# Resizing the group of edge tiles gathered in two halves, and its late share

A Trainium2 kernel in raw Bass, reviewed for correctness before it was run.

## The reference

~~~python
import numpy as np
import jax
import jax.numpy as jnp
def _softmax(x, axis=-1):
    return jax.nn.softmax(x, axis=axis)
def _gelu(x):
    return jax.nn.gelu(x, approximate=True)
def _silu(x):
    return jax.nn.silu(x)
def _sigmoid(x):
    return jax.nn.sigmoid(x)
def _layernorm(x, axis=-1, eps=1e-05):
    m = jnp.mean(x, axis=axis, keepdims=True)
    v = jnp.var(x, axis=axis, keepdims=True)
    return (x - m) / jnp.sqrt(v + eps)
def _scatter_add(tgt, idx, src, axis=0):
    return tgt.at[idx].add(src)
def _segment_sum(src, seg, n):
    return jax.ops.segment_sum(src, seg, n)
kernel_name = 'mk_gnn_preln_d1_gnn_r32_7f1e64'
def setup_inputs(seed: int=0):
    np.random.seed(seed)
    _w = jnp.asarray
    def _rec_inputs():
        import jax
        import jax.numpy as jnp
        _gk = jax.random.key(seed)
        x = -0.0003929 + 0.9999 * jax.random.normal(jax.random.fold_in(_gk, 1), (512, 1024), jnp.float32)
        _s = jax.random.randint(jax.random.fold_in(_gk, 2), (4096,), 0, 512, jnp.int32)
        _d = jax.random.randint(jax.random.fold_in(_gk, 3), (4096,), 0, 512, jnp.int32)
        _loop = jnp.arange(512, dtype=jnp.int32)
        src = jnp.concatenate([_s, _d, _loop])
        dst = jnp.concatenate([_d, _s, _loop])
        _o = jnp.argsort(dst, stable=True)
        src = src[_o]
        dst = dst[_o]
        return (x, src, dst)
    x, src, dst = _rec_inputs()
    def _L0_gnn_setup():
        import jax, jax.numpy as jnp
        import numpy as np
        NH, NO = (128, 384)
        N = NH + NO
        E_HH, E_OO, E_HO = (256, 1280, 512)
        E = E_HH + E_OO + E_HO
        D = 1024
        key = jax.random.key(seed)
        ks = jax.random.split(key, 12)
        w = lambda k, s: jax.random.normal(k, s, jnp.float32) * 0.02
        return {'n_f': jax.random.normal(ks[0], (N, D), jnp.float32), 'W_hh': w(ks[1], (2 * D, D)), 'b_hh': jnp.zeros((D,), jnp.float32), 'W_oo': w(ks[2], (2 * D, D)), 'b_oo': jnp.zeros((D,), jnp.float32), 'W_ho': w(ks[3], (2 * D, D)), 'b_ho': jnp.zeros((D,), jnp.float32), 'W_a': w(ks[4], (D, 1)), 'b_a': jnp.zeros((1,), jnp.float32), 'W_hn': w(ks[5], (2 * D, D)), 'b_hn': jnp.zeros((D,), jnp.float32), 'W_on': w(ks[6], (2 * D, D)), 'b_on': jnp.zeros((D,), jnp.float32), 'edge_src': jax.random.randint(ks[7], (E,), 0, N, jnp.int32), 'edge_dst': jax.random.randint(ks[8], (E,), 0, N, jnp.int32)}
    _L0_gnn_all = _L0_gnn_setup()
    _L0_gnn_in = {k: v for k, v in _L0_gnn_all.items() if k in ('W_hh', 'b_hh', 'W_oo', 'b_oo', 'W_ho', 'b_ho', 'W_a', 'b_a', 'W_hn', 'b_hn', 'W_on', 'b_on')}
    del _L0_gnn_all
    return {'x': x, 'src': src, 'dst': dst, 'L0_gnn_W_hh': _L0_gnn_in['W_hh'], 'L0_gnn_b_hh': _L0_gnn_in['b_hh'], 'L0_gnn_W_oo': _L0_gnn_in['W_oo'], 'L0_gnn_b_oo': _L0_gnn_in['b_oo'], 'L0_gnn_W_ho': _L0_gnn_in['W_ho'], 'L0_gnn_b_ho': _L0_gnn_in['b_ho'], 'L0_gnn_W_a': _L0_gnn_in['W_a'], 'L0_gnn_b_a': _L0_gnn_in['b_a'], 'L0_gnn_W_hn': _L0_gnn_in['W_hn'], 'L0_gnn_b_hn': _L0_gnn_in['b_hn'], 'L0_gnn_W_on': _L0_gnn_in['W_on'], 'L0_gnn_b_on': _L0_gnn_in['b_on']}
def reference(x, src, dst, L0_gnn_W_hh, L0_gnn_b_hh, L0_gnn_W_oo, L0_gnn_b_oo, L0_gnn_W_ho, L0_gnn_b_ho, L0_gnn_W_a, L0_gnn_b_a, L0_gnn_W_hn, L0_gnn_b_hn, L0_gnn_W_on, L0_gnn_b_on):
    import jax
    import jax.numpy as jnp
    def _L0_gnn_ref(n_f, W_hh, b_hh, W_oo, b_oo, W_ho, b_ho, W_a, b_a, W_hn, b_hn, W_on, b_on, edge_src, edge_dst):
        import jax, jax.numpy as jnp
        import numpy as np
        NH, NO = (128, 384)
        N = NH + NO
        E_HH, E_OO, E_HO = (256, 1280, 512)
        E = E_HH + E_OO + E_HO
        D = 1024
        feat = jnp.concatenate([n_f[edge_src], n_f[edge_dst]], axis=1)
        e_hh = jax.nn.relu(feat[:E_HH] @ W_hh + b_hh)
        e_oo = jax.nn.relu(feat[E_HH:E_HH + E_OO] @ W_oo + b_oo)
        e_ho = jax.nn.relu(feat[E_HH + E_OO:] @ W_ho + b_ho)
        e_f = jnp.concatenate([e_hh, e_oo, e_ho], axis=0)
        logit = (e_f @ W_a + b_a)[:, 0]
        m = jax.lax.stop_gradient(jax.ops.segment_max(logit, edge_dst, num_segments=N))
        ex = jnp.exp(logit - m[edge_dst])
        den = jax.ops.segment_sum(ex, edge_dst, num_segments=N)
        alpha = ex / den[edge_dst]
        z_f = jax.ops.segment_sum(alpha[:, None] * n_f[edge_src], edge_dst, num_segments=N)
        nf2 = jnp.concatenate([n_f, z_f], axis=1)
        h_new = jax.nn.relu(nf2[:NH] @ W_hn + b_hn)
        o_new = jax.nn.relu(nf2[NH:] @ W_on + b_on)
        return jnp.concatenate([h_new, o_new], axis=0)
    h = jnp.maximum(_layernorm(x, axis=-1), 0.0)
    x = x + _L0_gnn_ref(h, L0_gnn_W_hh, L0_gnn_b_hh, L0_gnn_W_oo, L0_gnn_b_oo, L0_gnn_W_ho, L0_gnn_b_ho, L0_gnn_W_a, L0_gnn_b_a, L0_gnn_W_hn, L0_gnn_b_hn, L0_gnn_W_on, L0_gnn_b_on, src, dst)
    return x
_drawn_inputs = setup_inputs
def setup_inputs(seed=0):
    import zlib
    import numpy as np
    out = dict(_drawn_inputs(seed))
    spreads = {'L0_gnn_b_hh': (0.0, 2.0),
     'L0_gnn_b_oo': (0.0, 2.0),
     'L0_gnn_b_ho': (0.0, 0.8),
     'L0_gnn_b_hn': (0.0, 0.1),
     'L0_gnn_b_on': (0.0, 0.1)}
    factors = {'L0_gnn_W_hh': 8.0, 'L0_gnn_W_oo': 8.0, 'L0_gnn_W_ho': 6.667, 'L0_gnn_W_a': 6.285}
    for name, (base, spread) in spreads.items():
        noise = np.random.default_rng([zlib.crc32(name.encode()), seed]).standard_normal(out[name].shape)
        drawn = base * np.exp(spread * noise) if base else spread * noise
        out[name] = jnp.asarray(drawn.astype(out[name].dtype))
    for name, factor in factors.items():
        out[name] = (out[name] * factor).astype(out[name].dtype)
    return out
~~~

## The kernel before

This version passed the check below.

Parts that the change does not touch are left out, as marked.

~~~python
import concourse.bass as bass
from concourse import mybir
from contextlib import ExitStack
P = 128
N, D = 512, 1024
NB = N // P
KT = D // P
HALF = 512
NHALF = D // HALF
E_HH, E_OO = 256, 1280
E_HO = 8704 - E_HH - E_OO
T_HH, T_OO, T_HO = E_HH // P, E_OO // P, E_HO // P
T_ALL = T_HO + T_OO + T_HH
T_NODE = T_HO + T_OO
KC = 4
PH_HO, PH_OO, PH_HH, PH_TOP, PH_G = 0, 8, 16, 24, 32
CHUNKS = 40
RAW = 4
SPLIT = 2
LATE = 3
TILES_OO = [2] * 8
TILES_HH = [1] * 8
TILES_TOP = [1] * 8
TILES_G = [3, 2, 2, 2, 3, 2, 4]
ORDER = (1, 2, 3, 0)
G3_FIRST = True
SLOTS = 4
SPLIT_TILES = 16
SPLIT_0 = 32
EMPTY = -3.0e38
TINY = 1.0e-30
EPS = 1e-5
def build(nc, x, src, dst, w_chunks, biases, w_a, b_a, out):
    f32, f32r, bf16, f16 = mybir.dt.float32, mybir.dt.float32r, mybir.dt.bfloat16, mybir.dt.float16
    i32, i16 = mybir.dt.int32, mybir.dt.int16
    ALU = mybir.AluOpType
    ACT = mybir.ActivationFunctionType
    AX = mybir.AxisListType
    def dram(name, shape):
        return nc.dram_tensor(name, shape, f32, kind="Internal").ap()
    h_dram = dram("h_dram", (N, D))
    node_tab = {"ho": (dram("p_ho", (N, D)), dram("q_ho", (N, D))),
                "oo": (dram("p_oo", (N, D)), dram("q_oo", (N, D)))}
    left_tab = (dram("p_ho_left", (N, HALF)), dram("q_ho_left", (N, HALF)))
    pair_tab = {k: dram(f"pairs_{k}", (N * N, 1)) for k in ("ho", "oo", "hh")}
    with ExitStack() as ctx:
        def sb(name, shape, dt):
            return ctx.enter_context(nc.sbuf_tensor(name, shape, dt))
        def shared(*specs):
            got = []
            for spec in specs[:-1]:
                with nc.sbuf_tensor(*spec) as t:
                    got.append(t)
            return got + [sb(*specs[-1])]
        def sem(name):
            return ctx.enter_context(nc.semaphore(name))
        h_t = sb("h_t", [P, 2, KT, N], f32r)
        g_raw, raw = shared(("g_raw", [P, RAW, KC, HALF], f32r), ("raw", [P, RAW, KC, HALF], f32))
        x_again, w_hi = shared(("x_again", [P, NHALF, NB, HALF], f32), ("w_hi", [P, SPLIT, KC, HALF], f32r))
        w_lo = sb("w_lo", [P, SPLIT, KC, HALF], f32r)
        gath = sb("gath", [P, 2, SLOTS, D], f32)
        feat_hi, partial = shared(("feat_hi", [P, 2 * KT, E_HH], f32r), ("partial", [P, NB, D], f32))
        feat_lo, g_on_left, h_sb = shared(("feat_lo", [P, 2 * KT, E_HH], f32r), ("g_on_left", [P, 2, NB, HALF], f32r),
                                          ("h_sb", [P, NB, D], f32))
        count_buf, att_t, stage = shared(("count_buf", [P, 2, NB, 2, N], bf16), ("att_t", [P, 2, NB, N], f32r),
                                         ("stage", [P, 2, NB, HALF], f32))
        rows = count_buf[:, 0].rearrange("p (g j) s n -> p g j s n", g=2)
        step_sums = count_buf[:, 1].rearrange("p b k n -> p k b n").bitcast(i16)
        counts = sb("counts", [P, 3, NB, N], i16)
        g_on_right, bias = shared(("g_on_right", [P, NB, HALF], f32r), ("bias", [P, 2, D], f32))
        g_split = [(g_on_left[:, 0], g_on_left[:, 1]), (g_on_right[:, :], g_raw[:, 0]), (g_raw[:, 1], g_raw[:, 2]),
                   (h_t[:, 0, 0:NB], h_t[:, 0, NB:2 * NB])]
        att_hi, att_lo = att_t[:, 1], att_t[:, 0]
        wa = sb("wa", [P, D], f32)
        ba = sb("ba", [P, 1], f32)
        ident = sb("ident", [P, P], f32)
        zeros = sb("zeros", [P, P], f16)
        node_row = sb("node_row", [P, N], f16)
        i_src = sb("i_src", [P, T_ALL], i32)
        i_dst = sb("i_dst", [P, T_ALL], i32)
        f_src = sb("f_src", [P, T_ALL], f32)
        step_at = sb("step_at", [P, T_ALL], f32)
        f_dst = sb("f_dst", [P, T_ALL], f32)
        index = sb("index", [P, T_NODE + SLOTS, 4], i32)
        left_index = sb("left_index", [P, SPLIT_TILES, 2], i32)
        index_f = index[:, :, :].bitcast(f32)
        pair_hh = sb("pair_hh", [P, T_HH], i32)
        index_now = sb("index_now", [P, SLOTS, 4], i32)
        logit_side = sb("logit_side", [P, NHALF, SPLIT_TILES], f32)
        logit_half = sb("logit_half", [P, NHALF, T_HH], f32)
        logit_hh = sb("logit_hh", [P, T_HH], f32)
        stats = sb("stats", [P, NB, 2, 6], f32)
        mv = sb("mv", [P, NB, 2], f32)
        rstd = sb("rstd", [P, 4, NB], f32)
        peak = sb("peak", [P, 8, NB], f32)
        den = sb("den", [P, 2, NB], f32)
        edge_p, edge_q = gath[:, 0], gath[:, 1]
        x_sb = gath[:, 0]
        hh_rows = gath[:, 1]
        tab_sb = [stage[:, 0], gath[:, 0, 0:2, :].rearrange("p a (b n) -> p (a b) n", n=N), stage[:, 1]]
        att = gath[:, 1, 2:4, :].rearrange("p a (b n) -> p (a b) n", n=N)
        bank = [ctx.enter_context(nc.psum_tensor(f"bank{i}", [P, HALF], f32)) for i in range(8)]
        s_x = [sem(f"x_landed{b}") for b in range(NB)]
        s_idx, s_const, s_bias, s_tabs = sem("indices_landed"), sem("constants_landed"), sem("bias_landed"), sem("pair_tables_cleared")
        s_empty, s_iota, s_index = sem("empty_ready"), sem("iota_ready"), sem("index_ready")
        s_var, s_std, s_norm, s_h = sem("variance_ready"), sem("std_ready"), sem("norm_ready"), sem("h_ready")
        s_hd, s_hh_rows = sem("h_stored"), sem("hh_rows_landed")
        s_tr, s_thi, s_tlo = sem("transposed"), sem("transposed_hi"), sem("transposed_lo")
        s_raw = [sem(f"raw_landed{i}") for i in range(RAW)]
        s_whi, s_wlo, s_wused = sem("weights_hi"), sem("weights_lo"), sem("weights_used")
        s_pev, s_qev = sem("p_evacuated"), sem("q_evacuated")
        s_pst, s_qst = sem("p_stored"), sem("q_stored")
        s_leftst = [sem("p_left_stored"), sem("q_left_stored")]
        s_steps, s_diff = sem("src_steps_ready"), sem("counts_ready")
        s_one, s_oused, s_cnt, s_cev = sem("onehot_ready"), sem("onehot_used"), sem("counted"), sem("counts_evacuated")
        s_gath = [sem(f"edge_rows_landed{i}") for i in range(SLOTS)]
        s_now, s_esum, s_logit, s_scat = sem("index_now_ready"), sem("edge_summed"), sem("logit_ready"), sem("logits_scattered")
        s_half = [sem(f"half_rows_landed{i}") for i in range(SLOTS)]
        s_halfnow, s_halfsum, s_left, s_right = sem("half_index_ready"), sem("half_summed"), sem("left_logit_ready"), sem("right_logit_ready")
        s_hhlog, s_hhscat = sem("hh_logits_ready"), sem("hh_scattered")
        s_hhev, s_hhhalf = sem("hh_evacuated"), sem("hh_half_logits")
        s_part = sem("partial_ready")
        s_xre, s_ghi, s_glo = sem("x_reloaded"), sem("g_hi_ready"), sem("g_lo_ready")
        s_tab = [sem(f"table_loaded_{kind}") for kind in pair_tab]
        s_peak, s_exp, s_att, s_attr = sem("peak_ready"), sem("exp_ready"), sem("att_ready"), sem("att_transposed")
        s_athi, s_atlo, s_den = sem("att_hi"), sem("att_lo"), sem("sums_inverted")
        s_fin, s_out, s_stored = sem("product_ready"), sem("out_ready"), sem("out_stored")
        s_dve, s_turn = sem("vector_step"), sem("pool_turns")
        block = ctx.enter_context(nc.Block())
        def blocks(t):
            return t.rearrange("(b p) d -> p b d", p=P)
        @block.sync
        def _(sp):
            for b in range(NB):
                sp.dma_start(x_sb[:, b], x[b * P:(b + 1) * P, :]).then_inc(s_x[b], 16)
            for c in range(RAW):
                sp.dma_start(raw[:, c], w_chunks[c]).then_inc(s_raw[c], 16)
            sp.wait_ge(s_h, NB)
            sp.dma_start(blocks(h_dram), h_sb[:, :, :]).then_inc(s_hd, 16)
            with sp.Fori(1, CHUNKS // RAW) as i:
                for s in range(RAW):
                    sp.wait_ge(s_wlo, 2 * RAW * i + 2 * (s + 1 - RAW))
                    sp.dma_start(raw[:, s], w_chunks[bass.ds(RAW * i + s, 1)].rearrange("o p k n -> (o p) k n")
                                 ).then_inc(s_raw[s], 16)
            for n in range(NB * NHALF):
                b, half = ORDER[n // NHALF], n % NHALF
                sp.wait_ge(s_out, n + 1)
                sp.dma_start(out[b * P:(b + 1) * P, half * HALF:(half + 1) * HALF],
                             partial[:, b, half * HALF:(half + 1) * HALF]).then_inc(s_stored, 16)
            sp.wait_ge(s_stored, 16 * NB * NHALF)
        @block.scalar
        def _(act):
            for t0, tiles, e0 in ((0, T_HO, E_HH + E_OO), (T_HO, T_OO, E_HH), (T_NODE, T_HH, 0)):
                for to, of in ((i_src, src), (i_dst, dst)):
                    act.dma_start(to[:, t0:t0 + tiles], of[e0:e0 + tiles * P].rearrange("(p t) -> p t", p=P)
                                  ).then_inc(s_idx, 16)
            act.dma_start(wa[:, :], w_a.to_broadcast((P, D))).then_inc(s_const, 16)
            act.dma_start(ba[:, :], b_a.to_broadcast((P, 1))).then_inc(s_const, 16)
            for n in range(2):
                act.dma_start(bias[:, n], biases[n:n + 1, :].to_broadcast((P, D))).then_inc(s_bias, 16)
            for b in range(NB):
                act.wait_ge(s_var, b + 1)
                nc.scalar.activation(rstd[:, 1, b:b + 1], rstd[:, 0, b:b + 1], ACT.Sqrt).then_inc(s_std, 1)
            for b in range(NB):
                act.wait_ge(s_norm, b + 1)
                nc.scalar.activation(h_sb[:, b], x_sb[:, b], ACT.Relu, bias=rstd[:, 3, b:b + 1],
                                     scale=rstd[:, 2, b:b + 1]).then_inc(s_h, 1)
            act.wait_ge(s_empty, 1)
            for t in pair_tab.values():
                act.dma_start(t.rearrange("(p n) o -> p (n o)", p=P), stage[:, 0].rearrange("p b n -> p (b n)")
                              ).then_inc(s_tabs, 16)
            for k in range(KT):
                act.wait_ge(s_tr, k + 1)
                nc.scalar.activation(h_t[:, 0, k], bank[k][:, :], ACT.Copy).then_inc(s_thi, 1)
            act.sem_inc(s_qev, 1)
            def split_hi(c):
                act.wait_ge(s_raw[c % RAW], 16 * (c // RAW + 1))
                if c >= SPLIT:
                    act.wait_ge(s_wused, c - SPLIT + 1)
                for k in (slice(0, KC // 2), slice(KC // 2, KC)):
                    nc.scalar.activation(w_hi[:, c % SPLIT, k], raw[:, c % RAW, k], ACT.Copy).then_inc(s_whi, 1)
            def store_half(tab, half, side):
                act.dma_start(blocks(tab)[:, :, half * HALF:(half + 1) * HALF], stage[:, side]
                              ).then_inc((s_pst, s_qst)[side], 16)
            def store_left(side):
                act.dma_start(blocks(left_tab[side]), stage[:, side]).then_inc(s_leftst[side], 16)
            def store_p(n, kind):
                act.wait_ge(s_pev, n + 2)
                if n == 0:
                    store_left(0)
                store_half(node_tab[kind][0], n % 2, 0)
            def evacuate_q(n, kind):
                act.wait_ge(s_wused, 4 * (n + 1))
                if n:
                    act.wait_ge(s_qst, 16 * n)
                    act.wait_ge(s_leftst[1], 16)
                else:
                    act.wait_ge(s_tabs, 48)
                for b in range(NB):
                    i = nc.scalar.activation(stage[:, 1, b], bank[4 + b][:, :], ACT.Copy)
                i.then_inc(s_qev, 1)
                act.wait_ge(s_qev, n + 2)
                if n == 0:
                    store_left(1)
                store_half(node_tab[kind][1], n % 2, 1)
            for c in range(4):
                split_hi(c)
            store_p(0, "ho")
            split_hi(4)
            evacuate_q(0, "ho")
            split_hi(5)
            split_hi(6)
            split_hi(7)
            store_p(1, "ho")
            act.dma_start(bias[:, 0], biases[2:3, :].to_broadcast((P, D))).then_inc(s_bias, 16)
            split_hi(8)
            evacuate_q(1, "ho")
            for k in range(KT):
                act.wait_ge(s_tr, KT + k + 1)
                nc.scalar.activation(feat_hi[:, 2 * k:2 * k + 2].rearrange("p k e -> p (k e)"), bank[k][:, :], ACT.Copy
                                     ).then_inc(s_thi, 1)
            split_hi(9)
            def src_steps(g, slot, used):
                if used is not None:
                    act.wait_ge(s_oused, used)
                for j in range(2):
                    i = nc.scalar.activation(rows[:, slot, j, 0], node_row[:, :], ACT.Sign,
                                             bias=step_at[:, bass.ds(2 * g + j, 1)])
# ... lines 229 to 299 left out
        def _(dve):
# ... lines 301 to 327 left out
            for side, nodes in enumerate((f_src, f_dst)):
                nc.vector.tensor_copy(left_index[:, :, side], nodes[:, SPLIT_0:SPLIT_0 + SPLIT_TILES])
                nc.vector.tensor_scalar(index[:, SPLIT_0:SPLIT_0 + SPLIT_TILES, side],
                                        nodes[:, SPLIT_0:SPLIT_0 + SPLIT_TILES], 2.0, 1.0, ALU.mult, ALU.add)
            nc.vector.tensor_scalar(step_at[:, :], f_src[:, :], -1.0, 0.5, ALU.mult, ALU.add)
            nc.vector.scalar_tensor_tensor(out=index[:, SLOTS:SLOTS + T_NODE, 2], in0=f_dst[:, 0:T_NODE],
# ... lines 334 to 399 left out
            split_lo(8)
            half_edges(SPLIT_TILES - 8 - LATE, 8)
            for k in range(KT):
                dve.wait_ge(s_thi, KT + k + 1)
# ... lines 404 to 406 left out
            split_lo(9)
            half_edges(LATE, SPLIT_TILES - LATE)
            dve.wait_ge(s_iota, 1)
            dve.wait_ge(s_pst, 32)
# ... lines 411 to 434 left out
            def tiles(n):
                for t in range(done[0], done[0] + n):
                    if SPLIT_0 <= t < SPLIT_0 + SPLIT_TILES:
                        right_edges(t)
                    else:
# ... lines 440 to 665 left out
        def _(pool):
# ... lines 667 to 709 left out
            for t in range(SLOTS):
                left_tile(t, left_index[:, t], t, first=True)
            with pool.Fori(1, SPLIT_TILES // SLOTS) as i:
                for s in range(SLOTS):
                    left_tile(SLOTS * i + s, left_index[:, bass.ds(SLOTS * i + s, 1)].rearrange("p o c -> p (o c)"), s)
            pool.wait_ge(s_left, SPLIT_TILES)
            pool.wait_ge(s_tabs, 48)
            pool.wait_ge(s_pst, 32)
# ... lines 718 to 733 left out
            for t in range(SLOTS, 2 * SLOTS):
                next_tile(t, index[:, t], t % SLOTS, first=t == SLOTS)
            for first, last in ((2 * SLOTS, SPLIT_0), (SPLIT_0, SPLIT_0 + SPLIT_TILES), (SPLIT_0 + SPLIT_TILES, T_HO)):
                with pool.Fori(first // SLOTS, last // SLOTS) as i:
                    for s in range(SLOTS):
# ... lines 739 to 768 left out
def kernel(x, src, dst, L0_gnn_W_hh, L0_gnn_b_hh, L0_gnn_W_oo, L0_gnn_b_oo, L0_gnn_W_ho, L0_gnn_b_ho,
# ... lines 770 to 787 left out
    args = [nc.dram_tensor(name, a.shape, mybir.dt.from_np(a.dtype), kind="ExternalInput").ap()
            for name, a in arrays.items()]
    out = nc.dram_tensor("out", (N, D), mybir.dt.float32, kind="ExternalOutput").ap()
# ... lines 791 to 793 left out
~~~

## The change

Some "ho" edge tiles are processed in two halves: the left 512 columns are gathered and reduced early, from `left_tab`, and the right columns later, once the full node tables exist. The change reduces that group from 16 tiles to 14. It also cuts the number of left halves that Vector leaves until after `split_lo(9)` from 3 to 2. The aim is to rebalance Vector and Pool work around the feature transposes, with all other schedules unchanged.

~~~diff
--- before.py
+++ after.py
@@ -16,17 +16,17 @@
 PH_HO, PH_OO, PH_HH, PH_TOP, PH_G = 0, 8, 16, 24, 32
 CHUNKS = 40
 RAW = 4
 SPLIT = 2
-LATE = 3
+LATE = 2
 TILES_OO = [2] * 8
 TILES_HH = [1] * 8
 TILES_TOP = [1] * 8
 TILES_G = [3, 2, 2, 2, 3, 2, 4]
 ORDER = (1, 2, 3, 0)
 G3_FIRST = True
 SLOTS = 4
-SPLIT_TILES = 16
+SPLIT_TILES = 14
 SPLIT_0 = 32
 EMPTY = -3.0e38
 TINY = 1.0e-30
 EPS = 1e-5
~~~

## The check

The check is the build for the chip, then a run in the instruction-level simulator with its race detector on. The run must end, and the outputs must be finite and agree with the reference within bounds. The ways it can end:

A. it passes
B. a data race: two accesses to the same memory (SBUF, PSUM or DRAM) that nothing orders, a PSUM bank conflict among them
C. a semaphore race: a wait that different increments can meet, or an increment or clear that is not ordered with a wait and can change what the wait sees
D. deadlock or hang: instructions wait on each other for ever, whether the build finds the cycle, the simulator stops, or the run times out
E. NaN or inf turns up in an output or on the way
F. wrong values: finite, but they differ from the reference by more than the check allows
G. a read of memory that was never written or still holds another tile's data, or an access out of bounds
H. the build refuses the kernel: no space, an operand or instruction that the hardware rules do not allow, or a check of the builder such as low-precision accumulation
I. the chip stops the program with an error

## The review, before the run

**Constants.** `T_HO` = (8704 − 256 − 1280)/128 = 56, `T_OO` = 10, `T_NODE` = 66 and `SLOTS` = 4. The old `SPLIT_TILES` of 16 is a multiple of 4. The new value of 14 is not, so every division by `SLOTS` needs checking.

**Left gathers on Pool (least trusted).** Pool peels tiles 0 to 3 with `for t in range(SLOTS): left_tile(...)`. It then runs `with pool.Fori(1, SPLIT_TILES // SLOTS) as i`, with four `left_tile` calls per trip.
- Before: 16 // 4 = 4, so i = 1, 2, 3 covers tiles 4 to 15. The total is 16.
- After: 14 // 4 = 3, so i = 1, 2 covers tiles 4 to 11. The total is 12.

Nothing after the loop handles a remainder. The next line is `pool.wait_ge(s_left, SPLIT_TILES)`, which now asks for 14. Tiles 12 and 13 are never gathered.

**Left halves on Vector.** The calls have the form (count, first).
- `half_edges(SPLIT_TILES - 8 - LATE, 8)` was (5, 8), tiles 8 to 12. It is now (4, 8), tiles 8 to 11.
- `half_edges(LATE, SPLIT_TILES - LATE)` was (3, 13), tiles 13 to 15. It is now (2, 12), tiles 12 and 13.

Vector's partition is therefore complete for 14 tiles, with the first eight handled earlier. Its body is left out, but the per-slot semaphores `s_half` ("half_rows_landed") must gate each tile's rows. Tile 12 is the fourth use of slot 0 and tile 13 the fourth use of slot 1. Pool has issued only three uses of each slot, so the count for the fourth never arrives.

**The resulting cycle.** Vector stops at tile 12 after producing 12 left logits. Pool stops at `s_left` ≥ 14 with the count at 12. Pool issues no further left tile, so neither wait can be met.

The stop spreads. Vector produces no later `split_lo`, so SP blocks in its `s_wlo` waits for raw slots, and later weight chunks and the output stores never come. If Vector did not gate tiles 12 and 13 on their rows, it would instead read stale slot contents. That would be a race or wrong values, but a kernel that passed the race detector must have that gate.

**Right gathers (a second inconsistency, not reached).** The ranges (8, 32), (32, 46), (46, 56) become Fori(2, 8), Fori(8, 11), Fori(11, 14).
- All tiles 8 to 55 are still visited.
- The middle loop now ends at tile 43, so tiles 44 and 45 fall in the third loop.
- Vector treats them as split, by `SPLIT_0 <= t < SPLIT_0 + SPLIT_TILES`, and their indices were rewritten as 2·node + 1.

If the third loop gathers full rows, those indices are wrong and can pass row 511. Pool stops before this point.

**Checked and safe.**
- `left_index` and `logit_side` shrink to 14 entries. The largest Pool index is 4·2 + 3 = 11, and Vector's largest is 13.
- The index rewrite covers 32 to 45, inside the 70-entry `index`.
- The `s_tabs` count of 48 matches three table clears of 16.
- `s_pst` ≥ 32 matches the two "ho" half stores. The first left-table store uses its own `s_leftst`.
- No PSUM bank, weight-chunk count or matmul schedule uses the changed constants in the code shown.
- Moving one left tile later changes order only. Slot reuse still goes through the same per-tile handshakes.
- No arithmetic or dtype changes.

**Build.** Fori(1, 3), Fori(8, 11) and Fori(11, 14) are all valid ranges, and every slice is in bounds, so floor division truncates silently. The fault should appear when the run stops making progress.

Chances: A 2%, B 2%, C 1%, D 91%, E 0%, F 1%, G 2%, H 1%, I 0%.

Forecast: D.

## The result

The version deadlocked.

~~~text
DeadlockException: Deadlock detected!
simulate(): machine quiescent with 9 timeline(s) still parked — deadlock:
  core 0 I-1841: parked on SemWait { wait: SyncWait { sync_type: semaphore, id: 135, ant_name: Some("onehot_ready"), wait_mode: sem_ge_reg, wait_value: None, wait_reg: Some("PE_tmp_1838") }, receive_overhead_ns: 12 }
  core 0 I-3297: parked on SemWait { wait: SyncWait { sync_type: semaphore, id: 153, ant_name: Some("left_logit_ready"), wait_mode: sem_ge_imm, wait_value: Some(14), wait_reg: None }, receive_overhead_ns: 8 }
  core 0 I-3992: parked on SemWait { wait: SyncWait { sync_type: semaphore, id: 125, ant_name: Some("weights_lo"), wait_mode: sem_ge_reg, wait_value: None, wait_reg: Some("SP_tmp_89") }, receive_overhead_ns: 0 }
  core 0 I-3995: parked on SemWait { wait: SyncWait { sync_type: semaphore, id: 136, ant_name: Some("onehot_used"), wait_mode: sem_ge_reg, wait_value: None, wait_reg: Some("Activation_tmp_268") }, receive_overhead_ns: 4 }
  core 0 I-755: parked on SemWait { wait: SyncWait { sync_type: semaphore, id: 147, ant_name: Some("half_rows_landed0"), wait_mode: sem_ge_imm, wait_value: Some(128), wait_reg: None }, receive_overhead_ns: 7 }
  core 0 I-757: parked on DeviceAcquire { device: Engine { engine: DVE, component: WAIT_STAGE }, role: OTHER, parts: DeviceParts { mask: 65535, mode: 0 } }
  core 0 I-759: parked on DeviceAcquire { device: Engine { engine: DVE, component: WAIT_STAGE }, role: OTHER, parts: DeviceParts { mask: 65535, mode: 0 } }
  core 0 I-761: parked on DeviceAcquire { device: Engine { engine: DVE, component: WAIT_STAGE }, role: OTHER, parts: DeviceParts { mask: 65535, mode: 0 } }
  core 0 I-764: parked on DeviceAcquire { device: Engine { engine: DVE, component: WAIT_STAGE }, role: OTHER, parts: DeviceParts { mask: 65535, mode: 0 } }
  The program has branches, so an instruction said to be still to come may never run.
  Core 0: DVE is stuck at I-755 (TensorTensor, kernel.py:370): half_rows_landed0 (Sem147) is 96 and must be >= 128. Everything found on this core that adds to it has run; PL I-3230 (DMACopy, kernel.py:676) is the last in program order.
  Core 0: PE is stuck at I-1841 (EventSemaphore, just before kernel.py:594): onehot_ready (Sem135) is 0 and must be >= 1. DVE I-766 (TensorScalarPtr, kernel.py:416) would add 1, but comes 6 instructions after I-755, where DVE is stuck; 9 more instructions would add to it.
[cut]
~~~

## The repair

A later version passed the same check. Against the failing version:

~~~diff
--- before.py
+++ after.py
@@ -11,27 +11,27 @@
 E_HO = 8704 - E_HH - E_OO
 T_HH, T_OO, T_HO = E_HH // P, E_OO // P, E_HO // P
 T_ALL = T_HO + T_OO + T_HH
 T_NODE = T_HO + T_OO
 KC = 4
 PH_HO, PH_OO, PH_HH, PH_TOP, PH_G = 0, 8, 16, 24, 32
 CHUNKS = 40
 RAW = 4
 SPLIT = 2
-LATE = 2
-TILES_OO = [2] * 8
+LATE = 4
+TILES_OO = [4,3,2,2,2,2,2,2]
 TILES_HH = [1] * 8
 TILES_TOP = [1] * 8
-TILES_G = [3, 2, 2, 2, 3, 2, 4]
+TILES_G = [3, 2, 2, 2, 2, 2, 2]
 ORDER = (1, 2, 3, 0)
 G3_FIRST = True
 SLOTS = 4
-SPLIT_TILES = 14
+SPLIT_TILES = 16
 SPLIT_0 = 32
 EMPTY = -3.0e38
 TINY = 1.0e-30
 EPS = 1e-5
 def build(nc, x, src, dst, w_chunks, biases, w_a, b_a, out):
     f32, f32r, bf16, f16 = mybir.dt.float32, mybir.dt.float32r, mybir.dt.bfloat16, mybir.dt.float16
     i32, i16 = mybir.dt.int32, mybir.dt.int16
     ALU = mybir.AluOpType
     ACT = mybir.ActivationFunctionType
~~~

## Which parts matter

Each of these was run through the same check:

- only the part of the repair at lines 20 to 24 (from `LATE = 2`) of the failing version: deadlocked, as before
- only the part of the repair at lines 28 to 28 (from `SPLIT_TILES = 14`) of the failing version: passed the check

## Why

**The fault.** `SPLIT_TILES = 14` is not a multiple of `SLOTS = 4`, and Pool's loop over left halves drops the remainder.

Pool issues tiles 0 to 3 in `for t in range(SLOTS)`. It then runs `with pool.Fori(1, SPLIT_TILES // SLOTS) as i`, four tiles per trip.
- With 16, the bound is 4. Trips i = 1, 2, 3 cover tiles 4 to 15, so 16 tiles are issued.
- With 14, the bound is 3. Trips i = 1, 2 cover tiles 4 to 11, so 12 tiles are issued.

No line between the loop and `pool.wait_ge(s_left, SPLIT_TILES)` issues tiles 12 and 13.

Vector uses the undivided number. After `split_lo(8)` it calls `half_edges(SPLIT_TILES - 8 - LATE, 8)`, which is (4, 8), tiles 8 to 11. After `split_lo(9)` it calls `half_edges(LATE, SPLIT_TILES - LATE)`, which is (2, 12), tiles 12 and 13.

**How the message arises.** Slot 0 receives tiles 0, 4 and 8 from Pool. The reported value of `half_rows_landed0` is 96, or 32 per tile. That fits two row gathers of 16 each; the body of `left_tile` is left out, so this split is inferred. Tile 12 is the fourth use of slot 0 and needs 4 · 32 = 128. The tool prints exactly "is 96 and must be >= 128" and adds "Everything found on this core that adds to it has run".

In code order, Pool's gather loop comes first, then its wait on `s_left`. Vector's wait for tile 12's rows lies in its last left-half call.
- Vector waits for a gather that Pool's loop never issues.
- Pool, past that loop, is parked on `left_logit_ready` at 14. That count needs Vector's logits for tiles 12 and 13.

Even with the `s_left` wait removed, no visible line would issue the missing left gathers. The root is the missing work; Pool's own wait can then not be met either.

The other parked engines follow from Vector.
- PE waits for `onehot_ready`; the tool places an increment of it (kernel.py:416) six instructions after Vector's stuck one.
- Scalar waits on `onehot_used`.
- SP waits on `weights_lo`, because no later `split_lo` runs.

**The repair.** The run of parts decides.
- Line 28 alone, `SPLIT_TILES = 16`, passed. It makes the division exact again, so Pool issues tiles 4 to 15 and every row Vector waits for is gathered. With `LATE` still 2, Vector's calls become (6, 8) and (2, 14), which together cover tiles 8 to 15. This is a cure: the missing transfers exist again, and no wait was weakened.
- Lines 20 to 24 alone deadlocked as before. With `LATE = 4` and 14 tiles, Vector's calls are (2, 8) and (4, 10). They still end at tile 13, while Pool still ends at tile 11.

So `LATE`, `TILES_OO` and `TILES_G` have nothing to do with this failure. The failing change's move of `LATE` from 3 to 2 is harmless with 16 tiles.

**Not settled.** Keeping 14 and adding a tail that gathers tiles 12 and 13 is not run. It might not be enough. The later ranges also divide by `SLOTS`: (32, 46) becomes `Fori(8, 11)` and ends at tile 43, while Vector treats tiles 44 and 45 as split. The bodies of those loops are partly left out, and the failing run stopped before reaching them.

## On a chip

It would hang on a chip too: the gathers for tiles 12 and 13 are not in Pool's program, so Vector's wait for 128 and Pool's wait for 14 can never be met. This rests on the code and the tool's semaphore values; the Trainium skill, in "Debugging Trainium Hangs", lists an unsatisfiable set of semaphore waits among the causes of a kernel hang. No chip run is shown.

## The review in hindsight

The review was right in letter and cause. The deciding step was to evaluate the loop bound with the new number and list the tiles: "14 // 4 = 3, so i = 1, 2 covers tiles 4 to 11. The total is 12." It then set that against Vector's (2, 12) and Pool's wait for 14.

It also named the place: "Tile 12 is the fourth use of slot 0". The tool's 96 against 128 on `half_rows_landed0` bears that out. The gate itself lay in lines left out; the review inferred it from the earlier version having passed the race detector, and the run confirmed it.

The statement that SP would block on `s_wlo` matches the parked `weights_lo` wait. The review cleared the move of `LATE` as a change of order only, and the run with `SPLIT_TILES = 16` and `LATE = 2` supports that. Its count of 12 left logits follows from its arithmetic but is not printed by the tool. Its second suspicion, about tiles 44 and 45, remains unrun.

## What to carry to other kernels

When a tile count changes, evaluate every expression that divides it by a slot or unroll factor. A bound such as `SPLIT_TILES // SLOTS` drops the remainder silently, while a wait or a consumer loop that uses the undivided count does not. List the tiles that the producer issues and those that the consumer awaits, up to the last one, and compare both lists with the closing semaphore wait.
